# A change to a kernel

A Trainium2 kernel in Tile for eight cores. Each change is traced through the code before it is run; then its result is given, and at the end why.

## The inputs

From the reference program:

~~~python
kernel_name = 'mk_adj_preln_d4_adj_r2_9f3f6d'
~~~

The reference program's inputs, by name, type and shape, before any split over the cores:

~~~text
x: bfloat16 [8, 1024, 64]
adj: bfloat16 [1024, 1024]
L0_gnn_H: bfloat16 [1024, 64]
L0_gnn_W: bfloat16 [64, 64]
L0_gnn_W_ind: bfloat16 [64, 64]
L0_gnn_a_node: bfloat16 [64]
L0_gnn_a_gn: bfloat16 [64]
L0_gnn_a_ge: bfloat16 [64]
L0_gnn_fcW: bfloat16 [64, 128]
L0_gnn_fcb: bfloat16 [128]
L0_gnn_av: bfloat16 [128]
L1_gnn_W: bfloat16 [64, 64]
L1_gnn_a: bfloat16 [128]
L2_gnn_net_params: bfloat16 [8192]
L3_gnn_Wh: bfloat16 [8, 64, 128]
L3_gnn_bh: bfloat16 [8, 128]
L3_gnn_W_out: bfloat16 [1024, 64]
L3_gnn_b_out: bfloat16 [64]
~~~

## The kernel

This version passes the check below. Parts that the changes do not touch are left out, as marked.

~~~python
import ml_dtypes
import numpy as np
import concourse.bass as bass
import concourse.tile as tile
from concourse import mybir
from contextlib import ExitStack
F32 = mybir.dt.float32
BF = mybir.dt.bfloat16
I32 = mybir.dt.int32
I16 = mybir.dt.int16
ALU = mybir.AluOpType
ACT = mybir.ActivationFunctionType
# ... lines 13 to 17 left out
def bc(ap, n):
    return ap.unsqueeze(len(ap.shape)).broadcast_to(list(ap.shape) + [n])
def bmid(ap, n):
    return ap.unsqueeze(1).broadcast_to([ap.shape[0], n, ap.shape[1]])
def exact(tc, ins, c):
    nc = tc.nc
    V, S, G, T, D = nc.vector, nc.scalar, nc.gpsimd, nc.tensor, nc.sync
    xin, X, mine, adjT, idb, idf, wcat, fcb, fcbb = (c[k] for k in ("xin", "X", "mine", "adjT", "idb", "idf", "wcat", "fcb", "fcbb"))
    with ExitStack() as es:
        wp = es.enter_context(tc.sbuf_pool(name="xw", bufs=1))
# ... lines 28 to 43 left out
        V.tensor_copy(out=X[:], in_=xin[:])
# ... lines 45 to 66 left out
        def transp(src):
            ps = psB([64, 1024], BF)
            for t in range(8):
                T.transpose(ps[:, t * 128 : (t + 1) * 128], src[:, t, :], idb)
# ... lines 71 to 78 left out
        def adj_mul(rhs, ncol, evac):
            for tq in range(2):
# ... lines 81 to 85 left out
                evac(ps, slice(tq * 4, tq * 4 + 4))
# ... lines 87 to 90 left out
        def attend(score, vals, o):
            for t in range(8):
# ... lines 93 to 100 left out
                for tm in range(8):
                    T.transpose(ps[:, tm, :], pe[:, tm, :], idb)
                pT = sb2([128, 8, 128], BF, "pT")
                S.copy(out=pT[:], in_=ps[:])
                pso = psB([128, 64])
                for tm in range(8):
                    T.matmul(pso[:], lhsT=pT[:, tm, :], rhs=vals[:, tm, :], start=(tm == 0), stop=(tm == 7))
# ... lines 108 to 115 left out
        for t in range(8):
# ... lines 117 to 121 left out
            S.copy(out=hwi[:, t, 0:64], in_=ps[:, 66:130])
        ps = mm2(wcat[:, 65:66].broadcast_to([64, 64]), hT, 64)
        lg = sb([64, 1024], F32, "lg")
        S.copy(out=lg[:], in_=ps[:])
        V.scalar_tensor_tensor(out=lg[:], in0=lg[:], scalar=0.2, in1=lg[:], op0=ALU.mult, op1=ALU.max)
        mb = sb([64, 1024], F32, "mb")
        V.tensor_tensor(out=lg[:], in0=lg[:], in1=c["mT"], op=ALU.mult)
        V.tensor_scalar(out=mb[:], in0=c["mT"], scalar1=1.0e9, scalar2=-1.0e9, op0=ALU.mult, op1=ALU.add)
        V.tensor_tensor(out=lg[:], in0=lg[:], in1=mb[:], op=ALU.add)
        mx = sb([64, 1], F32, "mx")
        V.reduce_max(out=mx[:], in_=lg[:], axis=AX.X)
        V.tensor_scalar(out=mx[:], in0=mx[:], scalar1=-1.0, scalar2=None, op0=ALU.mult)
        al = sb([64, 1024], BF, "al")
        De = sb([64, 1], F32, "De")
        S.activation(out=al[:], in_=lg[:], func=ACT.Exp, bias=mx[:], accum_out=De[:])
        V.reciprocal(out=De[:], in_=De[:])
        ps = psB([128, 8, 64], BF)
        for t in range(8):
            T.transpose(ps[:, t, :], al[:, t * 128 : (t + 1) * 128], idb[:64, :64])
        aln = sb([128, 8, 64], BF, "aln")
        V.tensor_copy(out=aln[:], in_=ps[:])
        ps = psB([64, 64])
# ... lines 144 to 146 left out
        V.tensor_scalar(out=ha[:, 1, :], in0=ps[:], scalar1=De[:], scalar2=None, op0=ALU.mult)
        aggx = sb([64, 64], BF, "aggx")
        V.tensor_copy(out=aggx[:], in_=ha[:, 1, :])
        he = sb([64, 64], F32, "he")
        elu(ha[:, 0, :], ha[:, 1, :], he[:])
        ps = psB([64, 2, 64])
# ... lines 153 to 155 left out
        V.tensor_copy(out=haT[:], in_=ps[:])
        ps = psB([128, 64])
        T.matmul(ps[:], lhsT=c["fcW"][:], rhs=haT[:, 0, :], start=True, stop=True)
        th = sb([128, 64], BF, "th")
        S.activation(out=th[:], in_=ps[:], func=ACT.Tanh, bias=fcb[:, 0:1])
        ps = psB([64, 2])
# ... lines 162 to 164 left out
        V.tensor_copy(out=sg[:], in_=ps[:])
        ps = psB([128, 2, 64])
        for i in range(2):
            T.matmul(ps[:, i, :], lhsT=sg[:, i : i + 1].broadcast_to([64, 128]), rhs=idf[:64, :64], start=True, stop=True)
        sgb = sb([128, 2, 64], F32, "sgb")
        V.tensor_copy(out=sgb[:], in_=ps[:])
        cf = sb([128, 8, 64], F32, "cf")
        V.tensor_tensor(out=cf[:], in0=c["mk"], in1=bmid(sgb[:, 0, :], 8), op=ALU.mult)
        be = sb([128, 8, 64], F32, "be")
        V.tensor_scalar(out=be[:], in0=c["mk"], scalar1=1.0e9, scalar2=-1.0e9, op0=ALU.mult, op1=ALU.add)
        V.tensor_tensor(out=cf[:], in0=cf[:], in1=be[:], op=ALU.add)
        m8 = sb([128, 8], F32, "m8")
        V.reduce_max(out=m8[:], in_=cf[:], axis=AX.X)
        V.tensor_tensor(out=cf[:], in0=cf[:], in1=bc(m8[:], 64), op=ALU.subtract)
        S.activation(out=cf[:], in_=cf[:], func=ACT.Exp)
        V.reduce_sum(out=m8[:], in_=cf[:], axis=AX.X)
        V.reciprocal(out=m8[:], in_=m8[:])
        V.tensor_tensor(out=cf[:], in0=cf[:], in1=bc(m8[:], 64), op=ALU.mult)
        V.tensor_tensor(out=be[:], in0=bmid(sgb[:, 1, :], 8), in1=bc(gn[:], 64), op=ALU.add)
        S.activation(out=be[:], in_=be[:], func=ACT.Tanh, scale=0.5)
        V.tensor_scalar(out=be[:], in0=be[:], scalar1=0.5, scalar2=0.5, op0=ALU.mult, op1=ALU.add)
        pair = sb([128, 2, 8, 64], F32, "pair")
        V.memset(pair[:, 1], 0.0)
        for e in range(64):
            ps = psB([128, 64])
            T.matmul(ps[:], lhsT=idb[0:64, e : e + 1].broadcast_to([64, 128]), rhs=aggx[:], start=True, stop=True)
# ... lines 191 to 193 left out
            V.tensor_tensor(out=z[:], in0=hW[:], in1=bmid(ab[:], 8), op=ALU.subtract)
            V.tensor_tensor(out=z[:], in0=z[:], in1=bc(be[:, :, e], 64), op=ALU.mult)
            V.tensor_tensor(out=z[:], in0=z[:], in1=bmid(ab[:], 8), op=ALU.add)
# ... lines 197 to 207 left out
        V.tensor_copy(out=pb16[:], in_=pair[:])
# ... lines 209 to 218 left out
        V.tensor_tensor(out=ci[:], in0=s2[:, 0, :], in1=s2[:, 1, :], op=ALU.subtract)
        S.activation(out=ci[:], in_=ci[:], func=ACT.Tanh, scale=0.5)
        V.tensor_scalar(out=ci[:], in0=ci[:], scalar1=0.5, scalar2=0.5, op0=ALU.mult, op1=ALU.add)
        V.tensor_tensor(out=X[:], in0=X[:], in1=pair[:, 1], op=ALU.add)
        df = sb([128, 8, 64], F32, "df")
        V.tensor_tensor(out=df[:], in0=pair[:, 0], in1=pair[:, 1], op=ALU.subtract)
        V.tensor_tensor(out=df[:], in0=df[:], in1=bc(ci[:], 64), op=ALU.mult)
        V.tensor_tensor(out=X[:], in0=X[:], in1=df[:], op=ALU.add)
# ... lines 227 to 229 left out
        for t in range(8):
# ... lines 231 to 233 left out
            S.copy(out=wh[:, t, :], in_=ps[:, 0:64])
        ps = mm2(c["w1c"][:, 65:66].broadcast_to([64, 128]), hT)
        e2b = sb([128, 8, 128], F32, "e2b")
        S.copy(out=e2b[:].rearrange("p a b -> p (a b)"), in_=ps[:])
# ... lines 238 to 250 left out
        V.tensor_tensor(out=X[:], in0=X[:], in1=df[:], op=ALU.add)
# ... lines 252 to 268 left out
        V.tensor_copy(out=hT3[:], in_=transp(h)[:])
        h3 = sb([128, 8, 64], BF, "h3")
        V.tensor_copy(out=h3[:], in_=h[:])
# ... lines 272 to 282 left out
        for hd in range(8):
# ... lines 284 to 289 left out
            S.activation(out=catT[:, hd, :], in_=ps[:], func=ACT.Identity, bias=c["bhf"][:, hd : hd + 1])
            V.scalar_tensor_tensor(out=catT[:, hd, :], in0=catT[:, hd, :], scalar=0.01, in1=catT[:, hd, :], op0=ALU.mult, op1=ALU.max)
        h2 = sb([128, 8, 64], BF, "h2")
        ps = psB([128, 8, 64])
# ... lines 294 to 296 left out
        V.tensor_copy(out=h2[:], in_=ps[:])
        h2T = transp(h2)
        attend(scores(h2T, h2T), h2, o1)
        V.tensor_tensor(out=o1[:], in0=o1[:], in1=bmid(c["bof"][:], 8), op=ALU.add)
        V.scalar_tensor_tensor(out=o1[:], in0=o1[:], scalar=0.01, in1=o1[:], op0=ALU.mult, op1=ALU.max)
        V.tensor_tensor(out=mine[:], in0=X[:], in1=o1[:], op=ALU.add)
def kernel(tc, ins, outs):
    nc = tc.nc
    V, S, G, T, D = nc.vector, nc.scalar, nc.gpsimd, nc.tensor, nc.sync
    out = outs[0]
    with ExitStack() as es:
        cp = es.enter_context(tc.sbuf_pool(name="const", bufs=1))
        esW = es.enter_context(ExitStack())
        wp = esW.enter_context(tc.sbuf_pool(name="work", bufs=1))
# ... lines 311 to 326 left out
        S.dma_start(out=con[:], in_=c1[:, :])
        idb = con[:, 0:128]
        trib = con[:, 128:256]
        con2 = cp.tile([128, 2057], BF, name="con2")
        jdiag = con2[:, 2048:2056]
# ... lines 332 to 340 left out
        S.dma_start(out=wcat[:, 66:130], in_=ins["L0_gnn_W_ind"][:, :])
        S.dma_start(out=Hn[:], in_=ins["L0_gnn_H"].rearrange("(p t) e -> p t e", t=8))
# ... lines 343 to 347 left out
        G.dma_start(out=fcW[:], in_=ins["L0_gnn_fcW"][:, :])
        fcbb = cp.tile([128, 2], BF, name="fcbb")
        G.dma_start(out=fcbb[:, 0:1], in_=ins["L0_gnn_fcb"].rearrange("(p o) -> p o", o=1))
        G.dma_start(out=fcbb[:, 1:2], in_=ins["L0_gnn_av"].rearrange("(p o) -> p o", o=1))
# ... lines 352 to 361 left out
        bh8 = cp.tile([8, 128], BF, name="bh8")
        bo1 = cp.tile([1, 64], BF, name="bo1")
        for g2 in range(2):
            D.dma_start(out=wpad[g2 * 64 : (g2 + 1) * 64, g2], in_=ins["L3_gnn_Wh"].rearrange("h c d -> c h d"))
        D.dma_start(out=wo[:], in_=ins["L3_gnn_W_out"].rearrange("(h d) c -> d h c", h=8))
        D.dma_start(out=bh8[:], in_=ins["L3_gnn_bh"][:, :])
        D.dma_start(out=bo1[:], in_=ins["L3_gnn_b_out"].rearrange("(o c) -> o c", o=1))
        onesb = cp.tile([128, 128], BF, name="onesb")
        G.memset(onesb[:], 1.0)
        kc5 = cp.tile([128, K0 // 2], F32, name="kc5")
        for g2 in range(2):
            gr = slice(g2 * 64, g2 * 64 + 64)
            for i in range(K0 // 2):
                G.memset(kc5[gr, i : i + 1], float(2 * i + g2 + 1))
# ... lines 376 to 385 left out
        G.tensor_copy(out=idf[:], in_=idb)
        nidb = cp.tile([128, 128], BF, name="nidb")
        G.tensor_scalar(out=nidb[:], in0=idb, scalar1=-1.0, scalar2=None, op0=ALU.mult)
        zrow = cp.tile([1, 512], BF, name="zrow")
        G.memset(zrow[:], 0.0)
        X = cp.tile([128, 8, 64], F32, name="X")
        adjn_v = adjn[:].rearrange("p t (m s) -> p t s m", s=8)
        adjT = cp.tile([128, 8, 1024], BF, name="adjT")
        def center(src, dt, st=None):
            if st is None:
# ... lines 396 to 405 left out
            half_c(slice(0, 4))
            V.tensor_tensor(out=dd[:], in0=dd[:], in1=dd[:], op=ALU.mult)
            V.tensor_scalar(out=vv[:], in0=vv[:], scalar1=4.0 / 64, scalar2=4e-5, op0=ALU.mult, op1=ALU.add)
            half_c(slice(4, 8))
# ... lines 410 to 427 left out
        def norm_bound(ps, col, name):
            T.matmul(ps[:], lhsT=col.broadcast_to([64, 128]), rhs=col, start=True, stop=True)
            b = cp.tile([128, 1], F32, name=name)
            def first():
                V.tensor_scalar(out=b[:], in0=ps[:], scalar1=66.0, scalar2=None, op0=ALU.mult)
                G.tensor_tensor(out=b[:], in0=b[:], in1=half[:], op=ALU.pow)
            return b, first, lambda: V.tensor_scalar(out=b[:], in0=b[:], scalar1=-1.0, scalar2=None, op0=ALU.mult)
        def transp(pool, src, hf, o, E, relu=True):
            ps = pool([64, 512], BF)
            for i in range(4):
                T.transpose(ps[:, i * 128 : (i + 1) * 128], src[:, hf * 4 + i, :], idb)
            sl = slice(hf * 512, hf * 512 + 512)
            if E is S:
# ... lines 441 to 457 left out
        def psT(shape, dt=F32):
            return pt.tile(shape, dt, name="pst", tag="t")
        def psQ(shape, dt=F32):
            return pq.tile(shape, dt, name="psq_", tag="q")
        def adjT_mm(tm):
            ps = (psT if tm % 2 == 0 else psB)([128, 8, 128], BF)
            for t in range(8):
                T.transpose(ps[:, t, :], adjn_v[:, t, tm, :], idb)
            return ps
        def adjT_ev(tm, ps):
            (S.copy if tm % 2 == 0 else V.tensor_copy)(out=adjT[:, tm, :].rearrange("p (t n) -> p t n", t=8), in_=ps[:])
# ... lines 469 to 474 left out
        G.tensor_copy(out=wcat[:, 0:64], in_=w0[:])
        def warm(n):
            ps = psG([128, 512])
            for i in range(n):
                T.matmul(ps[:], lhsT=onesb[:], rhs=onesb[:].unsqueeze(1).broadcast_to([128, 4, 128]), start=True, stop=True)
        psw = psQ([64, 64], BF)
        T.transpose(psw[:], w0[:], idb[:64, :64])
# ... lines 482 to 485 left out
        V.tensor_copy(out=w0T[:], in_=psw[:])
        psw = psQ([64, 2])
        T.matmul(psw[:], lhsT=w0T[:], rhs=avec[:, 0:2], start=True, stop=True)
        V.tensor_copy(out=wcat[:, 64:66], in_=psw[:])
        transp(psB, xc, 1, hT, S)
        c0, c0_first, c0_neg = norm_bound(psT([128, 1]), wcat[:, 65:66], "c0")
# ... lines 492 to 495 left out
        rstd(
# ... lines 497 to 500 left out
            lambda: V.tensor_scalar(out=mk[:], in0=Hn[:].unsqueeze(2).broadcast_to([128, 8, 2, 64]), scalar1=0.0, scalar2=None, op0=ALU.is_gt),
# ... lines 502 to 510 left out
        tqs = [(slice(0, 3), 3), (slice(3, 6), 3), (slice(6, 8), 2)]
# ... lines 512 to 520 left out
        psm = [psT([128, 512], BF), psQ([128, 512], BF)]
        for c in range(2):
            for t in range(4):
                T.transpose(psm[c][:, t * 128 : (t + 1) * 128], mk[:, c * 4 + t].rearrange("p a e -> p (a e)"), idb)
            S.copy(out=mT[:, c * 512 : (c + 1) * 512], in_=psm[c][:])
        warm(1)
# ... lines 527 to 530 left out
        warm(1)
        V.scalar_tensor_tensor(out=sn[:], in0=gs[:, :, 1], scalar=0.2, in1=gs[:, :, 1], op0=ALU.mult, op1=ALU.max)
        S.activation(out=hww[:, :, 64], in_=sn[:], func=ACT.Exp, bias=c0[:])
        for (tt, n), ps in zip(tqs, pw_):
            V.tensor_tensor(out=hW[:, tt], in0=ps[:, :n, 0:64], in1=bc(y[:, tt], 64), op=ALU.mult)
            S.copy(out=hwi[:, tt, 0:64], in_=ps[:, :n, 66:130])
        V.tensor_tensor(out=hww[:, :, 0:64], in0=hW[:], in1=hww[:, :, 64:65].broadcast_to([128, 8, 64]), op=ALU.mult)
        ps = psB([128, 65])
# ... lines 539 to 541 left out
        def rank(c):
            cs = slice(c * 512, (c + 1) * 512)
# ... lines 544 to 546 left out
        warm(2)
        rank(0)
        D0 = wp.tile([128, 2], F32, name="D0")
        V.reciprocal(out=D0[:, 1:2], in_=ps[:, 64:65])
        ha = wp.tile([128, 2, 64], F32, name="ha")
        he = wp.tile([128, 64], F32, name="he")
        S.activation(out=he[:], in_=ps[:, 0:64], func=ACT.Exp, scale=D0[:, 1:2])
        S.activation(out=ha[:, 1, :], in_=ps[:, 0:64], func=ACT.Copy, scale=D0[:, 1:2])
        S.copy(out=D0[:, 0:1], in_=ps[:, 64:65])
        rank(1)
        V.tensor_scalar(out=he[:], in0=he[:], scalar1=1.0, scalar2=-1.0, op0=ALU.min, op1=ALU.add)
        V.tensor_tensor(out=ha[:, 0, :], in0=ha[:, 1, :], in1=he[:], op=ALU.max)
        for g2 in range(2):
            gr = slice(g2 * 64, g2 * 64 + 64)
            G.tensor_copy(out=aggx[gr, g2], in_=ha[gr, 1])
# ... lines 562 to 566 left out
        V.tensor_copy(out=haT[:], in_=psh[:])
        hwb = hWf[:].unsqueeze(1).broadcast_to([128, 2, 64, 8])
# ... lines 569 to 573 left out
        def slot_mm(k, ths=(0, 1)):
            if 0 in ths:
                kps[k] = psA([128, 8, 2, 64])
            for th in ths:
                hs = slice(th * 4, th * 4 + 4)
                T.matmul(kps[k][:, hs], lhsT=nidb[:], rhs=hW[:, hs].unsqueeze(2).broadcast_to([128, 4, 2, 64]), start=True, stop=False)
                for t in range(th * 4, th * 4 + 4):
                    T.matmul(kps[k][:, t].rearrange("p k f -> p (k f)"), lhsT=oh[:, k, t * 128 : (t + 1) * 128], rhs=aggx[:].rearrange("p k f -> p (k f)"), start=False, stop=(t % 4 == 3))
        def slot_ev(k):
            dk[k] = w2.tile([128, 2, 64, 8], BF, name="dk", tag="kx")
            S.copy(out=dk[k][:].rearrange("p k f t -> p t k f"), in_=kps[k][:])
        def slot_mix(k):
            bk = bmb[:, 2 * k : 2 * k + 2, :].unsqueeze(2).broadcast_to([128, 2, 64, 8])
            z[k] = w2.tile([128, 2, 64, 8], BF, name="hz", tag="hpe")
            V.tensor_tensor(out=z[k][:], in0=dk[k][:], in1=bk, op=ALU.mult)
            V.tensor_tensor(out=z[k][:], in0=z[k][:], in1=hwb, op=ALU.add)
            ez[k] = w2.tile([128, 2, 64, 8], BF, name="hez", tag="hpT")
            S.activation(out=ez[k][:], in_=z[k][:], func=ACT.Exp)
        def slot_elu(k):
            V.tensor_scalar(out=ez[k][:], in0=ez[k][:], scalar1=1.0, scalar2=-1.0, op0=ALU.min, op1=ALU.add)
            V.tensor_tensor(out=ez[k][:], in0=ez[k][:], in1=z[k][:], op=ALU.max)
            ck = cfb[:, 2 * k : 2 * k + 2, :].unsqueeze(2).broadcast_to([128, 2, 64, 8])
            ec[k] = w2.tile([128, 2, 64, 8], BF, name="hec", tag="hec")
            (V if k == L - 1 else G).tensor_tensor(out=ec[k][:], in0=ez[k][:], in1=ck, op=ALU.mult)
        def slot_sum(k):
            for i in range(2):
                T.matmul(psg[:], lhsT=idb, rhs=ec[k][:, i].rearrange("p f t -> p (f t)"), start=(k + i == 0), stop=(k + i == L))
        psb = psQ([128, 1])
        T.matmul(psb[:], lhsT=onesb[:], rhs=aab[:, 0:1], start=True, stop=True)
        pst = psB([128, 64])
        T.matmul(pst[:], lhsT=fcW[:], rhs=haT[:, 0, :], start=True, stop=True)
        th = wp.tile([128, 64], BF, name="th")
        S.activation(out=th[:], in_=pst[:], func=ACT.Tanh, bias=fcb[:, 0:1])
        for tt, n in tqs:
            S.copy(out=hWf[:, :, tt].rearrange("p f t -> p t f"), in_=hW[:, tt])
        pss = psB([128, 2])
        grs = [slice(g2 * 64, g2 * 64 + 64) for g2 in range(2)]
        for gr in grs:
            T.matmul(pss[gr, 1:2], lhsT=haT[:, 1, :], rhs=avec[:, 2:3], start=True, stop=True)
        V.tensor_scalar(out=nmx[:], in0=psb[:], scalar1=-1.0, scalar2=None, op0=ALU.mult)
        one_hot(1)
        for gr in grs:
            T.matmul(pss[gr, 0:1], lhsT=th[:], rhs=fcbb[:, 1:2], start=True, stop=True)
        slot_mm(0, (0,))
        sx = wp.tile([128, 3], BF, name="sx")
        V.tensor_copy(out=sx[:, 1:2], in_=pss[:, 1:2])
        one_hot(2)
        V.tensor_tensor(out=sx[:, 2:3], in0=pss[:, 1:2], in1=sx[:, 1:2], op=ALU.subtract)
        S.activation(out=sx[:, 0:1], in_=pss[:, 0:1], func=ACT.Exp, bias=nmx[:])
        one_hot(3)
        one_hot(4)
        psS = [psB([128, 8, L, 3]) for _ in grs]
        for i in range(L):
# ... lines 627 to 639 stand in the diff
        S.activation(out=be[:], in_=be[:], func=ACT.Tanh, scale=0.5)
        m8 = wp.tile([128, 8], F32, name="m8")
        V.reduce_sum(out=m8[:], in_=sc[:, :, :, 0], axis=AX.X)
        m8r = wp.tile([128, 8], F32, name="m8r")
        V.reciprocal(out=m8r[:], in_=m8[:])
        V.tensor_scalar(out=bmb[:].rearrange("p k t -> p t k"), in0=be[:], scalar1=-0.5, scalar2=0.5, op0=ALU.mult, op1=ALU.add)
        V.tensor_tensor(out=cfb[:].rearrange("p k t -> p t k"), in0=sc[:, :, :, 0], in1=bc(m8r[:], K0), op=ALU.mult)
        G.tensor_tensor(out=hwi[:, :, 0:64], in0=hwi[:, :, 0:64], in1=bc(y[:], 64), op=ALU.mult)
        ok = cp.tile([128, 8], F32, name="ok")
        fm = cp.tile([128, 4], F32, name="fm")
        G.memset(ok[:], 1.0)
        G.memset(fm[:], 0.0)
        lim = cp.tile([128, 2], F32, name="lim")
        G.memset(lim[:, 0:1], -float(K0))
        G.memset(lim[:, 1:2], -16.0)
        G.memset(wpad[0:64, 1], 0.0)
        G.memset(wpad[64:128, 0], 0.0)
        dsum = wp.tile([128, 8], F32, name="dsum")
        asq = wp.tile([128, 8], F32, name="asq")
        junk = wp.tile([128, 1024], BF, name="junk")
        code = wp.tile([128, 1024], BF, name="code", tag="code")
        anyb = wp.tile([128, 1024], BF, name="anyb", tag="idp")
        rkk = wp.tile([128, 1024], BF, name="rkk", tag="rkk")
        gat = wp.tile([128, 16, 1024], BF, name="gat")
        negN = wp.tile([128, 8, 1024], BF, name="negN")
        cops = {}
        def squares(ts):
            for t in ts:
                S.activation(out=junk[:], in_=adjn[:, t, :], func=ACT.Square, accum_out=asq[:, t : t + 1])
        def negs(ts):
            for t in ts:
                G.tensor_scalar(out=negN[:, t, :], in0=adjn[:, t, :], scalar1=-NEG, scalar2=NEG, op0=ALU.mult, op1=ALU.add)
        def code_mm(jh, jis):
            if jis.start == 0:
                cops[jh] = (psQ, psT)[jh]([128, 4, 128])
            for ji in jis:
                for t in range(8):
                    T.matmul(cops[jh][:, ji, :], lhsT=adjn_v[:, t, jh * 4 + ji, :], rhs=idp[:, t, :], start=(t == 0), stop=(t == 7))
            if jis.stop == 4:
                S.copy(out=code[:, jh * 512 : (jh + 1) * 512], in_=cops[jh][:].rearrange("p a b -> p (a b)"))
        def gats(E, ss):
            for s in ss:
                E.tensor_scalar(out=gat[:, s, :], in0=rkk[:], scalar1=float(s + 1), scalar2=None, op0=ALU.is_equal)
        def adj_mul(rhs, ncol, evac, lt=adjT):
            pss = []
            for tq in range(2):
# ... lines 686 to 690 left out
                if evac is None:
# ... lines 692 to 697 left out
        def ev0(ps, t0, nt):
            tt = slice(t0, t0 + nt)
# ... lines 700 to 704 left out
        for k in range(L):
            if k == 0:
                psw1, psw2 = psQ([64, 2]), psB([64, 64], BF)
                T.matmul(psw1[:], lhsT=w1[:], rhs=a1[:], start=True, stop=True)
                T.transpose(psw2[:], w1[:], idb[:64, :64])
            if k == 1:
                nT, nT_first, nT_neg = norm_bound(psQ([128, 1]), w1c[:, 65:66], "nT")
            if k + 1 < L:
                slot_ev(k + 1)
                tps = [adjT_mm(2 * k), adjT_mm(2 * k + 1)]
            if k + 2 < L:
                slot_mm(k + 2)
# ... lines 717 to 748 left out
        V.tensor_copy(out=pair[:, 1, 0:4], in_=pgv[:, 0:4])
        S.copy(out=pair[:, 1, 4:8], in_=pgv[:, 4:8])
        pTs_ = [w2.tile([64, 1024], BF, name=f"pT{i}", tag="hT") for i in range(2)]
        transp(psQ, pair[:, 0], 0, pTs_[0], S, False)
# ... lines 753 to 755 left out
        transp(psQ, pair[:, 1], 1, pTs_[1], V, False)
        G.tensor_tensor(out=X[:], in0=xin[:], in1=pair[:, 1], op=ALU.add)
# ... lines 758 to 763 left out
        bhf = cp.tile([128, 8], F32, name="bhf")
        bhb = cp.tile([128, 8], BF, name="bhb")
        cbo = cp.tile([128, 1], F32, name="cbo")
        bof = cp.tile([128, 64], F32, name="bof")
        for i in range(2):
            for c in range(2):
                cs = slice(c * 512, (c + 1) * 512)
# ... lines 771 to 773 left out
        V.tensor_scalar(out=anyb[:], in0=code[:], scalar1=1.0, scalar2=None, op0=ALU.min)
        df = wp.tile([128, 8, 64], F32, name="df", tag="s2b")
        V.tensor_tensor(out=df[:], in0=pair[:, 0], in1=pair[:, 1], op=ALU.subtract)
        V.tensor_scalar(out=df[:], in0=df[:], scalar1=0.5, scalar2=None, op0=ALU.mult)
        V.tensor_tensor(out=X[:], in0=X[:], in1=df[:], op=ALU.add)
# ... lines 779 to 781 left out
        ps = psT([128, 8])
        for t in range(8):
            for i in range(2):
                T.matmul(ps[:, t : t + 1], lhsT=thp[:, i, t * 128 : (t + 1) * 128], rhs=fcbb[:, 1:2] if i == 0 else aab[:, 1:2], start=(i == 0), stop=(i == 1))
        warm(7)
        ci = wp.tile([128, 8], F32, name="ci")
        S.activation(out=ci[:], in_=ps[:], func=ACT.Tanh, scale=0.5)
        for c in range(2):
            cs = slice(c * 512, (c + 1) * 512)
            V.scalar_tensor_tensor(out=rkk[:, cs], in0=psr[:, c], scalar=1.0, in1=anyb[:, cs], op0=ALU.add, op1=ALU.mult)
        hf = slice(5, 8)
        G.tensor_tensor(out=df[:, hf], in0=df[:, hf], in1=bc(ci[:, hf], 64), op=ALU.mult)
        G.tensor_tensor(out=X[:, hf], in0=X[:, hf], in1=df[:, hf], op=ALU.add)
        hf = slice(0, 5)
        V.tensor_tensor(out=df[:, hf], in0=df[:, hf], in1=bc(ci[:, hf], 64), op=ALU.mult)
        V.tensor_tensor(out=X[:, hf], in0=X[:, hf], in1=df[:, hf], op=ALU.add)
        xc, y, rstd = center(X, BF)
        negs(range(3, 8))
        hT = w2.tile([64, 1024], BF, name="hT1", tag="hT")
        transp(psB, xc, 0, hT, S)
        transp(psB, xc, 1, hT, S)
        rstd()
        whn = cp.tile([128, 8, 65], BF, name="whn")
        ev = cp.tile([128, 8, 2], F32, name="ev")
        pws = []
        for tq in range(2):
            ps = psB([128, 4, 66])
            for i in range(4):
                t = tq * 4 + i
                T.matmul(ps[:, i, :], lhsT=hT[:, t * 128 : (t + 1) * 128], rhs=w1c[:], start=True, stop=True)
            V.tensor_tensor(out=ev[:, tq * 4 : tq * 4 + 4, :], in0=ps[:, :, 64:66], in1=bc(y[:, tq * 4 : tq * 4 + 4], 2), op=ALU.mult)
            pws.append(ps)
        Rn = cp.tile([128, 8], BF, name="Rn")
        S.activation(out=Rn[:], in_=ev[:, :, 0], func=ACT.Exp, scale=-0.8, bias=nTs[:, 0:1])
        Bj = wp.tile([128, 2, 8], F32, name="Bj")
        S.activation(out=Bj[:, 1, :], in_=ev[:, :, 1], func=ACT.Exp, scale=0.2, bias=nTs[:, 1:2])
        S.activation(out=Bj[:, 0, :], in_=ev[:, :, 1], func=ACT.Exp, scale=0.8, bias=nTs[:, 0:1])
        yB = wp.tile([128, 8], F32, name="yB")
        V.tensor_tensor(out=yB[:], in0=y[:], in1=Bj[:, 1, :], op=ALU.mult)
        S.copy(out=whn[:, :, 64], in_=Bj[:, 1, :])
        def whn_mul(tq):
            tt = slice(tq * 4, tq * 4 + 4)
            V.tensor_tensor(out=whn[:, tt, 0:64], in0=pws[tq][:, :, 0:64], in1=bc(yB[:, tt], 64), op=ALU.mult)
        Ar = wp.tile([128, 8, 512], BF, name="Ar", tag="k8")[:, 0:2]
        for hf in range(2):
            ps = psT([128, 512]) if hf == 0 else psQ([128, 512])
            for t in range(4):
                T.matmul(ps[:, t * 128 : (t + 1) * 128], lhsT=Rn[:, hf * 4 + t : hf * 4 + t + 1].broadcast_to([128, 128]), rhs=idb, start=True, stop=True)
# ... lines 830 to 836 stand in the diff
            S.activation(out=tg[:], in_=rkk[:], func=ACT.Abs, bias=gb[:, s : s + 1])
            S.activation(out=gat[:, s, :], in_=tg[:], func=ACT.Relu, scale=-1.0, bias=1.0)
        neg1 = cp.tile([128, 1], F32, name="neg1")
        G.memset(neg1[:], -1.0)
        S.activation(out=X[:], in_=X[:], func=ACT.Identity, bias=neg1[:])
        Pm = wp.tile([128, 8, 1024], BF, name="Pm", tag="p20")
        psP = [psB([128, 4, 65]) for _ in range(2)]
        for q in range(2):
            T.matmul(psP[q][:].rearrange("p a b -> p (a b)"), lhsT=onesb[0:1, :], rhs=zrow[:, 0:260], start=True, stop=False)
        for tm in range(8):
            V.tensor_scalar(out=Pm[:, tm, :], in0=Ar.rearrange("p a b -> p (a b)"), scalar1=Bj[:, 0, tm : tm + 1], scalar2=None, op0=ALU.max)
            if tm == 2:
                whn_mul(1)
            E = G if tm in (0, 1, 2) else V
            E.tensor_tensor(out=Pm[:, tm, :], in0=Pm[:, tm, :], in1=adjT[:, tm, :], op=ALU.mult)
        def acc(tm):
            for t in range(8):
                T.matmul(psP[t // 4][:, t % 4, :], lhsT=Pm[:, tm, t * 128 : (t + 1) * 128], rhs=whn[:, tm, :], start=False, stop=(tm == 2 and t % 4 == 3))
        wT = wp.tile([128, 8, 128], BF, name="wT")
        psw = psQ([128, 8, 128], BF)
        for hd in range(8):
            for g2 in range(2):
# ... lines 859 to 864 stand in the diff
        psw = psT([128, 8, 64])
        for hd in range(8):
            T.matmul(psw[:, hd, :], lhsT=wT[:, hd, :], rhs=wT[:, hd, 0:64], start=True, stop=True)
        for g2 in range(2):
            S.activation(out=Gbd[g2 * 64 : (g2 + 1) * 64, :, g2, :], in_=psw[g2 * 64 : (g2 + 1) * 64], func=ACT.Copy, scale=-1.0)
        acc(4)
        psw = psQ([128, 8, 64])
        for hd in range(8):
            T.matmul(psw[:, hd, :], lhsT=wT[:, hd, :], rhs=wo[:, hd, :], start=True, stop=True)
        for g2 in range(2):
# ... lines 875 to 889 stand in the diff
        warm(14)
        gats(V, range(3, 4))
        o1 = wp.tile([128, 8, 64], F32, name="o1")
        ez1 = wp.tile([128, 8, 64], F32, name="ez1", tag="s2b")
        D1 = wp.tile([128, 8], F32, name="D1")
        dmn = wp.tile([128, 8], F32, name="dmn")
        st2 = w2.tile([128, 8, 6], F32, name="ln_st", tag="ln_st")
        for tq in range(2):
            tt = slice(tq * 4, tq * 4 + 4)
            V.reciprocal(out=dg[:, tt], in_=psP[tq][:, :, 64])
            V.tensor_tensor(out=o1[:, tt, :], in0=psP[tq][:, :, 0:64], in1=bc(dg[:, tt], 64), op=ALU.mult)
            S.activation(out=ez1[:, tt, :], in_=o1[:, tt, :], func=ACT.Exp)
        for tq in range(2):
            tt = slice(tq * 4, tq * 4 + 4)
            V.scalar_tensor_tensor(out=X[:, tt, :], in0=o1[:, tt, :], scalar=0.0, in1=X[:, tt, :], op0=ALU.max, op1=ALU.add)
        for tq in range(2):
            tt = slice(tq * 4, tq * 4 + 4)
# ... lines 907 to 928 stand in the diff
        transp(psB, xc, 1, zT, S)
        warm(2)
        rstd()
        zw = w2.tile([128, 8, 64], BF, name="zw", tag="zw")
        for tq in range(2):
            ps = psB([128, 4, 64])
            for i in range(4):
                t = tq * 4 + i
                T.matmul(ps[:, i, :], lhsT=zT[:, t * 128 : (t + 1) * 128], rhs=w2g[:, 0, :], start=True, stop=True)
# ... lines 938 to 944 stand in the diff
        G.tensor_copy(out=wo2[:, :, 1, :], in_=wo[:])
        Si = wp.tile([128, 8, 16, 8], BF, name="Si")
        G.tensor_copy(out=Si[:], in_=idb.rearrange("p (g i) -> p i g", i=8).unsqueeze(3).broadcast_to([128, 8, 16, 8]))
        pwr = cp.tile([128, 1], I16, name="pwr")
        G.tensor_copy(out=pwr[:], in_=con2[:, 2056:2057])
        def evz(ps, t0, nt):
            if t0 == 0:
                S.activation(out=zn[:, 0:4], in_=ps[:], func=ACT.Relu)
            else:
                V.tensor_scalar(out=zn[:, 4:8], in0=ps[:], scalar1=0.0, scalar2=None, op0=ALU.max)
        adj_mul(zw, 64, evz)
        zT = w2.tile([64, 1024], BF, name="zT2", tag="hT")
        transp(psB, zn, 0, zT, S, False)
        transp(psB, zn, 1, zT, V, False)
        zw = w2.tile([128, 8, 64], BF, name="zw", tag="zw")
        for tq in range(2):
            ps = psB([128, 4, 64])
            for i in range(4):
                t = tq * 4 + i
                T.matmul(ps[:, i, :], lhsT=zT[:, t * 128 : (t + 1) * 128], rhs=w2g[:, 1, :], start=True, stop=True)
            tt = slice(tq * 4, tq * 4 + 4)
            if tq == 0:
                S.copy(out=zw[:, tt], in_=ps[:])
# ... lines 968 to 984 stand in the diff
        for hd in range(8):
            for g2 in range(2):
# ... lines 987 to 998 stand in the diff
        Qbd = qq.rearrange("p (q g h t) -> p q g h t", q=64, g=2, h=8)
        qz = qq.rearrange("p (q g r) -> p q g r", q=64, g=2)
        G.memset(qz[0:64, :, 1, :], 0.0)
        G.memset(qz[64:128, :, 0, :], 0.0)
        esA.close()
        esB = ExitStack()
        pk = esB.enter_context(tc.psum_pool(name="pk", bufs=2))
        pS = esB.enter_context(tc.psum_pool(name="pS", bufs=2))
        pN = esB.enter_context(tc.psum_pool(name="pN", bufs=1))
        pT = esB.enter_context(tc.psum_pool(name="pT", bufs=1))
        pU = esB.enter_context(tc.psum_pool(name="pU", bufs=1))
        p2 = esB.enter_context(tc.psum_pool(name="p2", bufs=1))
        order = ExitStack()
        order.enter_context(tc.manual_schedule(engines={ET.PE, ET.DVE, ET.Activation}))
        hT = w2.tile([128, 8, 64], BF, name="hT3", tag="hT")
        for hf, pool, tag in ((0, pT, "t"), (1, p2, "h2")):
            ps = pool.tile([128, 4, 64], BF, name="psT", tag=tag)
            for t in range(4):
                for g2 in range(2):
                    gs_ = slice(g2 * 64, g2 * 64 + 64)
                    T.transpose(ps[gs_, t, :], h[gs_, hf * 4 + t, :], idb[gs_, gs_])
            if hf == 0:
                S.copy(out=hT[:, 0:4], in_=ps[:])
            else:
# ... lines 1023 to 1035 stand in the diff
                for i in range(4):
                    T.matmul(mps[c][:, i], lhsT=Si[:, c * 4 + i].rearrange("p g t -> p (g t)"), rhs=kc[:], start=True, stop=True)
                S.copy(out=kb[:, c * 4 : c * 4 + 4], in_=mps[c][:])
        def mask2():
            for c in range(2):
                cs = slice(c * 4, c * 4 + 4)
                V.tensor_tensor(out=kb[:, cs], in0=kb[:, cs], in1=pwr[:].unsqueeze(2).broadcast_to([128, 4, 128]), op=ALU.bitwise_and)
                V.tensor_scalar(out=MB[:, cs], in0=kb[:, cs], scalar1=0.0, scalar2=-NEG, op0=ALU.is_equal, op1=ALU.mult)
        def q_mm(pool, tag, qh, hp):
            ps = pool.tile([128, 2, 8, 32], F32, name="psq", tag=tag)
            for i in range(2):
                T.matmul(ps[:, i], lhsT=Gbd[:, 2 * hp + i].rearrange("p a c -> p (a c)"), rhs=hT[:, :, qh * 32 : qh * 32 + 32], start=True, stop=True)
            return ps
        def q_ev(ps, qh, hp):
            qs, hs = slice(qh * 32, qh * 32 + 32), slice(2 * hp, 2 * hp + 2)
# ... lines 1051 to 1057 stand in the diff
                mask1()
        mask2()
        order.close()
        UT = wp.tile([128, 32, 2, 8, 8], BF, name="UT", tag="k8")
        gv = gat[:].rearrange("m s (j g q) -> m j g s q", j=8, g=2)
        rmx = cp.tile([128, 64], F32, name="rmx")
        ph2l = []
        h2T = cp.tile([64, 1024], BF, name="h2T")
        h2v = h2T[:].rearrange("c (t g q pp) -> c pp q g t", t=8, g=2, pp=2)
        def cat_in(v, hd, pool, tag):
            ps = pool.tile([128, 2, 2, 128], F32, name="psc", tag=tag)
            for i in range(2):
                for pp in range(2):
                    T.matmul(ps[:, i, pp], lhsT=wpad[:, pp, hd + i, :], rhs=UT[:, v * 8 : v * 8 + 8, :, hd + i, :], start=True, stop=True)
            return ps
        def cat_relu(ps, hd, E):
            ct = w2.tile([128, 2, 2, 128], BF, name="ct", tag="ct")
            for i in range(2):
                if E is V:
                    V.tensor_scalar(out=ct[:, i], in0=ps[:, i], scalar1=bhf[:, hd + i : hd + i + 1], scalar2=0.0, op0=ALU.add, op1=ALU.max)
                else:
                    S.activation(out=ct[:, i], in_=ps[:, i], func=ACT.Relu, bias=bhf[:, hd + i : hd + i + 1])
            return ct
        def cat_out(v, hd, ct):
            if not ph2l:
                ph2l.append(p2.tile([128, 512], F32, name="ph2", tag="h2"))
            po = ph2l[0][:, v * 128 : v * 128 + 128]
            for i in range(2):
                T.matmul(po, lhsT=Mp[:, hd + i].rearrange("p a c -> p (a c)"), rhs=UT[:, v * 8 : v * 8 + 8, :, hd + i, :], start=(hd + i == 0), stop=False)
                for pp in range(2):
                    T.matmul(po, lhsT=wo2[:, hd + i, 1 - pp : 3 - pp].rearrange("p a c -> p (a c)"), rhs=ct[:, i, pp], start=False, stop=(hd + i == 7 and pp == 1))
            if hd == 6:
                pv = po.rearrange("c (q g t) -> c q g t", q=8, g=2)
                S.activation(out=h2v[:, 0, v * 8 : v * 8 + 8], in_=pv[0:64], func=ACT.Identity, scale=0.99, bias=cbo[0:64])
                V.tensor_scalar(out=h2v[:, 1, v * 8 : v * 8 + 8], in0=pv[64:128], scalar1=0.99, scalar2=cbo[64:128], op0=ALU.mult, op1=ALU.add)
        kxs, kns, pes, pTl, kps = {}, {}, {}, {}, {}
        def gather(B, hf, out=True):
            if hf == 0:
                kxs[B] = w2.tile([128, 8, 128], BF, name="kx", tag="kx")
            q0 = B * 8 + hf * 4
            ps = pk.tile([128, 8, 16, 4], F32, name="psk", tag="k")
            for j in range(8):
                for g2 in range(2):
                    T.matmul(ps[g2 * 64 : (g2 + 1) * 64, j], lhsT=h[:, j, :], rhs=gv[:, j, g2, :, q0 : q0 + 4], start=True, stop=True)
            kps[B, hf] = ps
            if out:
                gather_out(B, hf)
        def gather_out(B, hf):
            S.copy(out=kxs[B][:, hf * 4 : hf * 4 + 4].rearrange("p q (s j) -> p q s j", j=8), in_=kps[B, hf][:].rearrange("p j s q -> p q s j"))
        def score(B, hf):
            ps = pS.tile([128, 4, 128], F32, name="pss", tag="s")
            T.matmul(ps[:], lhsT=sel[:, B], rhs=MB[:, hf * 4 : hf * 4 + 4, :], start=True, stop=False)
            for ii in range(4):
                i = hf * 4 + ii
                T.matmul(ps[:, ii, :], lhsT=Qbd[:, B * 8 + i].rearrange("p g h t -> p (g h t)"), rhs=kxs[B][:, i, :], start=False, stop=(ii == 3))
            V.tensor_reduce(out=rmx[:, B * 8 + hf * 4 : B * 8 + hf * 4 + 4], in_=ps[:], axis=AX.X, op=ALU.min)
            return ps
        def expo(B, hf, ps):
            if hf == 0:
                pes[B] = w2.tile([128, 8, 128], BF, name="hpe", tag="hpe")
                Dhs[B] = w2.tile([128, 2, 8], F32, name="Dh", tag="Dh")
            for ii in range(4):
                i = hf * 4 + ii
                S.activation(out=pes[B][:, i], in_=ps[:, ii], func=ACT.Exp, scale=-1.0, bias=rmx[:, B * 8 + i : B * 8 + i + 1], accum_out=Dhs[B][:, 0, i : i + 1])
        def normal(B, hf):
            hs = slice(hf * 4, hf * 4 + 4)
            V.reciprocal(out=Dhs[B][:, 1, hs], in_=Dhs[B][:, 0, hs])
            G.tensor_tensor(out=pes[B][:, hs], in0=pes[B][:, hs], in1=bc(Dhs[B][:, 1, hs], 128), op=ALU.mult)
        def flip(B, hf):
            if hf == 0:
                psTs[B] = pT.tile([128, 8, 128], BF, name="pst", tag="t")
            for i in range(hf * 4, hf * 4 + 4):
                T.transpose(psTs[B][:, i, :], pes[B][:, i, :], idb)
        def attend(B):
            psu = pU.tile([128, 4, 2, 64], F32, name="psu", tag="u")
            for i in range(8):
                for g2 in range(2):
                    T.matmul(psu[(i % 2) * 64 : (i % 2) * 64 + 64, i // 2, g2, :], lhsT=kns[B][:, i, g2, :], rhs=pTl[B][:, i, g2 * 64 : (g2 + 1) * 64], start=True, stop=True)
            V.tensor_copy(out=UT[:, B * 4 : B * 4 + 4].rearrange("p q g h t -> p (q g h t)"), in_=psu[:].rearrange("p q g r -> p (q g r)"))
        Dhs, psTs = {}, {}
        with tc.manual_schedule(engines={ET.PE, ET.DVE, ET.Activation}):
            gather(0, 0)
            gather(0, 1)
            late = None
            for B in range(9):
                v, c0 = (B - 3) // 2, 0 if B % 2 else 4
# ... lines 1144 to 1151 stand in the diff
                    cat_out(*late)
                    late = None
                if B >= 3:
                    ct = cat_relu(cat_in(v, c0, pk, "k"), c0, S)
                if B < 7:
                    gather(B + 1, 0, False)
                if B < 8:
                    pss.append(score(B, 1))
                if B > 0:
                    flip(B - 1, 0)
                if B < 8:
                    psn = pN.tile([128, 8, 128], BF, name="psn", tag="n")
                    for i in range(8):
                        T.transpose(psn[:, i, :], kxs[B][:, i, :], idb)
                    kns[B] = w2.tile([128, 8, 2, 64], BF, name="kxn", tag="kxn")
                    V.tensor_copy(out=kns[B][:].rearrange("p q g f -> p q (g f)"), in_=psn[:])
                    expo(B, 0, pss[0])
                    normal(B, 0)
                if B < 7:
                    gather_out(B + 1, 0)
                if B > 0:
                    flip(B - 1, 1)
                    pTl[B - 1] = w2.tile([128, 8, 128], BF, name="hpT", tag="hpT")
                    V.tensor_copy(out=pTl[B - 1][:], in_=psTs[B - 1][:])
                if B < 7:
                    gather(B + 1, 1)
                if B >= 3:
                    cat_out(v, c0, ct)
                    late = (v, c0 + 2, cat_relu(cat_in(v, c0 + 2, pk, "k"), c0 + 2, V))
                if B > 0:
                    attend(B - 1)
                if B < 8:
                    expo(B, 1, pss[1])
            cat_out(*late)
            cps = [cat_in(3, 0, pS, "s"), cat_in(3, 2, pS, "s"), cat_in(3, 4, pk, "k")]
            ct = cat_relu(cps[0], 0, V)
            ct2 = cat_relu(cps[1], 2, S)
            cat_out(3, 0, ct)
            cps.append(cat_in(3, 6, pS, "s"))
            cat_out(3, 2, ct2)
            ct = cat_relu(cps[2], 4, V)
            ct2 = cat_relu(cps[3], 6, S)
            cat_out(3, 4, ct)
            cat_out(3, 6, ct2)
# ... lines 1196 to 1199 left out
        pT = esD.enter_context(tc.psum_pool(name="pT2", bufs=2))
        pU = esD.enter_context(tc.psum_pool(name="pU2", bufs=2))
        h2 = cp.tile([128, 8, 65], BF, name="h2")
        G.memset(h2[:, :, 64:65], 1.0)
        ps = pU.tile([128, 8, 64], BF, name="psh", tag="u")
        for t in range(8):
            T.transpose(ps[:, t, :], h2T[:, t * 128 : (t + 1) * 128], idb[:64, :64])
        V.tensor_tensor(out=h2[:, :, 0:64], in0=ps[:], in1=bmid(bof[:], 8), op=ALU.add)
# ... lines 1208 to 1211 left out
        for t in range(8):
# ... lines 1213 to 1220 left out
            psT_ = pT.tile([128, 8, 128], BF, name="pst2", tag="t")
            for tm in range(8):
                T.transpose(psT_[:, tm, :], pe[:, tm, :], idb)
            pTs = w2.tile([128, 8, 128], BF, name="opT", tag="hpT")
            if t in (1, 3, 6):
                S.copy(out=pTs[:], in_=psT_[:])
# ... lines 1227 to 1230 left out
            for tm in range(8):
                T.matmul(pso[:, t % 4, :], lhsT=pTs[:, tm, :], rhs=h2[:, tm, :], start=(tm == 0), stop=(tm == 7))
            if t % 4 == 3:
                tt = slice(t - 3, t + 1)
# ... lines 1235 to 1265 left out
        with tc.If(flag != 0, preferred_fallthrough_block=False):
            exact(tc, ins, dict(xin=xin, X=X, mine=mine, adjT=adjT, idb=idb, idf=idf, wcat=wcat, avec=avec, fcW=fcW, fcbb=fcbb, fcb=fcb, mk=mk[:, :, 0, :], mT=mT[0:64], w1c=w1c, w2g=w2g, w3=wpad[0:64, 0], wo=wo, Gt=Gbd[0:64, :, 0], bhf=bhf, bof=bof))
# ... lines 1268 to 1273 left out
~~~

## The check

Each version is built for the chip and then run in the instruction-level simulator with its race detector on. The run must end, and the outputs must be finite and agree with the reference within bounds. A version can fail by a data race, a semaphore race, a deadlock, NaN or inf, wrong values, a read of memory that it has not written, or a refusal by the build. The simulator fills memory that was never written with NaN and refuses most reads of bytes that still belong to an earlier tile. Tile gives a tile its slot at its first write; tiles of one tag take their slots in the order in which the code first writes them, while other ready work may be reordered; a deadlock over slots is found when the kernel is built. The race detector takes semaphore waits and drains, with what follows from them, as order. Queue order serves between TensorE's matmuls and transposes, except in the row-tile case below; on another engine it does not order a compute instruction's write after an earlier compute instruction's read, whatever the distance. It also counts as data races, when nothing orders them, two engines on one PSUM bank and 32-partition quadrant, reads included; two matmuls from different row tiles of one tiling mode into one bank and quadrant; and two Pool instructions in which different Q7 cores both read or both write the same 16 partitions, the cores being counted from each operand's start partition. A wait on an engine's compute instruction covers its earlier compute instructions. Most reads of SBUF or PSUM bytes last written under another tensor's name are refused, padding included.

## Change 1, to the kernel above

~~~diff
--- before.py
+++ after.py
@@ -627,13 +627,13 @@
             for g2, gr in enumerate(grs):
                 for t in range(8):
                     T.matmul(psS[g2][:, t, i, :], lhsT=oh[gr, i, t * 128 : (t + 1) * 128], rhs=sx[gr, :], start=True, stop=True)
-        slot_mm(0, (1,))
-        slot_ev(0)
-        slot_mm(1)
         sc = wp.tile([128, 8, K0, 3], F32, name="sc")
         scv = sc[:].rearrange("p t (i g) c -> p t i g c", g=2)
         V.tensor_copy(out=scv[:, :, :, 0], in_=psS[0][:])
         S.copy(out=scv[:, :, :, 1], in_=psS[1][:])
+        slot_mm(0, (1,))
+        slot_ev(0)
+        slot_mm(1)
         be = wp.tile([128, 8, K0], F32, name="be")
         V.tensor_tensor(out=be[:], in0=sc[:, :, :, 1], in1=bc(gs[:, :, 0], K0), op=ALU.add)
         V.tensor_tensor(out=be[:], in0=be[:], in1=sc[:, :, :, 2], op=ALU.add)
@@ -830,7 +830,7 @@
             if hf == 0:
                 whn_mul(0)
             (S.copy if hf == 0 else V.tensor_copy)(out=Ar[:, hf], in_=ps[:])
-        tg = wp.tile([128, 1024], BF, name="tg")
+        tg = wp.tile([128, 1024], BF, name="tg", tag="tg")
         gb = cp.tile([128, 3], F32, name="gb")
         def gat_act(s):
             G.memset(gb[:, s : s + 1], -float(s + 1))
@@ -859,6 +859,7 @@
                 T.transpose(psw[:, hd, g2 * 64 : (g2 + 1) * 64], wpad[0:64, 0, hd, :], idb[:64, :64])
         S.copy(out=wT[:], in_=psw[:])
         warm(4)
+        gat_act(0)
         acc(3)
         warm(1)
         acc(0)
@@ -875,15 +876,6 @@
             S.activation(out=Mp[g2 * 64 : (g2 + 1) * 64, :, g2, :], in_=psw[g2 * 64 : (g2 + 1) * 64], func=ACT.Copy, scale=0.01 / 0.99)
         acc(5)
         acc(1)
-        psw = psT([128, 8], BF)
-        T.transpose(psw[:], bh8[:], idb[:8, :8])
-        S.copy(out=bhf[:], in_=psw[:])
-        S.copy(out=bhb[:], in_=psw[:])
-        psw = psQ([128, 64])
-        T.matmul(psw[:], lhsT=onesb[0:1, :], rhs=bo1[:], start=True, stop=True)
-        S.copy(out=bof[:], in_=psw[:])
-        gat_act(0)
-        gat_act(1)
         acc(6)
         acc(7)
         acc(2)
@@ -907,22 +899,34 @@
             V.scalar_tensor_tensor(out=X[:, tt, :], in0=ez1[:, tt, :], scalar=1.0, in1=X[:, tt, :], op0=ALU.min, op1=ALU.add)
             for t in range(tq * 4, tq * 4 + 4):
                 V.bn_stats(out=st2[:, t, :], in_=X[:, t, :])
+        psw = psT([128, 8], BF)
+        T.transpose(psw[:], bh8[:], idb[:8, :8])
+        S.copy(out=bhf[:], in_=psw[:])
+        S.copy(out=bhb[:], in_=psw[:])
+        psw = psQ([128, 64])
+        T.matmul(psw[:], lhsT=onesb[0:1, :], rhs=bo1[:], start=True, stop=True)
+        S.copy(out=bof[:], in_=psw[:])
         gkv = gat[:].rearrange("m s (j g) -> m g (s j)", j=8)
         cdv = code[:].rearrange("m (j g) -> m g j", j=8)
         wjm = wp.tile([128, 128, 8], BF, name="wjm", tag="idp")
-        wjs = {"g": 0}
-        def wj(n):
-            for g in range(wjs["g"], wjs["g"] + n):
-                gh, gi = g // 64, g % 64
-                if gi == 0:
-                    wjs[gh] = (psQ, psT)[gh]([128, 64, 8])
-                T.matmul(wjs[gh][:, gi, :], lhsT=gkv[:, g], rhs=cdv[:, g], start=True, stop=True)
-            wjs["g"] += n
-        def wj_ev(gh):
-            S.copy(out=wjm[:, gh * 64 : gh * 64 + 64, :], in_=wjs[gh][:])
-            G.tensor_tensor(out=wjm[:, gh * 64 : gh * 64 + 64, :], in0=wjm[:, gh * 64 : gh * 64 + 64, :], in1=bmid(jdiag, 64), op=ALU.mult)
+        wjs = {}
+        def wj(n, ps=None, first=0):
+            wjs["ps"] = psQ([128, 2, 32, 8]) if ps is None else ps
+            for g2 in range(2):
+                for gi in range(32):
+                    g = g2 * 64 + first * 8 + gi
+                    T.matmul(wjs["ps"][:, g2, gi, :], lhsT=gkv[:, g], rhs=cdv[:, g], start=True, stop=True)
+        wjv = wjm[:].rearrange("k (a b) j -> k a b j", a=2)
+        def wj_ev(E=None, first=0):
+            o = wjv[:, :, first * 8 : first * 8 + 32]
+            jb = jdiag.unsqueeze(1).unsqueeze(1).broadcast_to([128, 2, 32, 8])
+            if E is V:
+                V.tensor_tensor(out=o, in0=wjs["ps"][:], in1=jb, op=ALU.mult)
+            else:
+                S.copy(out=o, in_=wjs["ps"][:])
+                G.tensor_tensor(out=o, in0=o, in1=jb, op=ALU.mult)
+        gat_act(1)
         gat_act(2)
-        squares(range(0, 1))
         xc, y, rstd = center(X, BF, st2)
         zT = w2.tile([64, 1024], BF, name="hT2", tag="hT")
         transp(psB, xc, 0, zT, S)
@@ -938,7 +942,7 @@
             tt = slice(tq * 4, tq * 4 + 4)
             V.tensor_tensor(out=zw[:, tt], in0=ps[:], in1=bc(y[:, tt], 64), op=ALU.mult)
         warm(2)
-        squares(range(1, 4))
+        squares(range(0, 3))
         zn = w2.tile([128, 8, 64], BF, name="zn", tag="zw")
         gats(V, range(4, 10))
         G.memset(wo2[:], 0.0)
@@ -968,17 +972,15 @@
             else:
                 V.tensor_copy(out=zw[:, tt], in_=ps[:])
         gats(V, range(10, 16))
-        squares(range(4, 8))
+        squares(range(3, 7))
         def ev2(ps, t0, nt):
             V.scalar_tensor_tensor(out=X[:, t0 : t0 + nt, :], in0=ps[:], scalar=0.0, in1=X[:, t0 : t0 + nt, :], op0=ALU.max, op1=ALU.add)
         adj_mul(zw, 64, ev2)
         V.reciprocal(out=D1[:], in_=dg[:])
-        def wj_half():
-            for n in (11, 11, 11, 11, 10, 10):
-                wj(n)
-                warm(1)
-        wj_half()
-        wj_ev(0)
+        wj(64)
+        wj_ev()
+        warm(5)
+        squares(range(7, 8))
         S.activation(out=junk[:], in_=rk[:], func=ACT.Relu, bias=lim[:, 0:1], accum_out=fm[:, 0:1])
         S.activation(out=junk[:], in_=rkk[:], func=ACT.Relu, bias=lim[:, 1:2], accum_out=fm[:, 1:2])
         psw = psB([128, 1])
@@ -987,12 +989,10 @@
                 T.matmul(psw[:], lhsT=wo2[:, hd, g2 : g2 + 2].rearrange("p a c -> p (a c)"), rhs=bhb[:, hd : hd + 1], start=(hd == 0 and g2 == 0), stop=(hd == 7 and g2 == 1))
         S.activation(out=cbo[:], in_=psw[:], func=ACT.Copy, scale=0.01)
         xc, y, rstd = center(X, F32)
-        wj_half()
         rstd()
         h = w2.tile([128, 8, 64], BF, name="ln_h", tag="ln_h")
         for hf in (slice(0, 4), slice(4, 8)):
             V.scalar_tensor_tensor(out=h[:, hf], in0=xc[:, hf], scalar=0.0, in1=bc(y[:, hf], 64), op0=ALU.max, op1=ALU.mult)
-        V.tensor_tensor(out=wjm[:, 64:128, :], in0=wjs[1][:], in1=bmid(jdiag, 64), op=ALU.mult)
         order.close()
         qq = wp.tile([128, 8, 1024], BF, name="qq", tag="p20")
         qq = qq[:].rearrange("p a b -> p (a b)")
@@ -1023,13 +1023,18 @@
                 V.tensor_copy(out=hT[:, 4:8], in_=ps[:])
         MB = wp.tile([128, 8, 128], BF, name="MB")
         kc = wp.tile([128, 128], BF, name="kc")
-        kb = wp.tile([128, 8, 128], I16, name="kb", tag="code")
+        G.memset(kc[:], 0.0)
+        kb = wp.tile([128, 8, 128], I16, name="kb", tag="tg")
         mps = {}
-        def mask0():
-            ps = pT.tile([128, 128], F32, name="psc", tag="t")
-            for j in range(8):
-                T.matmul(ps[:], lhsT=wjm[:, :, j], rhs=idb, start=(j == 0), stop=(j == 7))
-            S.copy(out=kc[:], in_=ps[:])
+        def mask0(pool, tag, first):
+            ps = pool.tile([128, 128], F32, name="psc", tag=tag)
+            for g2 in range(2):
+                gr = slice(g2 * 64 + first * 8, g2 * 64 + first * 8 + 32)
+                for j in range(8):
+                    T.matmul(ps[gr], lhsT=wjm[:, gr, j], rhs=idb, start=(j == 0), stop=(j == 7))
+            for g2 in range(2):
+                gr = slice(g2 * 64 + first * 8, g2 * 64 + first * 8 + 32)
+                S.copy(out=kc[gr], in_=ps[gr])
         def mask1():
             for c in range(2):
                 mps[c] = pk.tile([128, 4, 128], F32, name="psm", tag="k")
@@ -1051,7 +1056,7 @@
             S.copy(out=Qbd[0:64, qs, 0, hs, :], in_=ps[0:64].rearrange("p h t q -> p q h t"))
             V.tensor_copy(out=Qbd[64:128, qs, 1, hs, :], in_=ps[64:128].rearrange("p h t q -> p q h t"))
         qps = [q_mm(*a, 0, hp) for hp, a in enumerate([(pS, "s"), (pS, "s"), (pU, "u"), (pN, "n")])]
-        mask0()
+        mask0(p2, "h2", 0)
         for hp in range(4):
             q_ev(qps[hp], 0, hp)
             if hp == 1:
@@ -1144,8 +1149,15 @@
                 if B < 8:
                     pss = [score(B, 0)]
                 if B < 3:
-                    for hp in ((0, 1), (2,), (3,))[B]:
+                    for hp in ((0, 1, 2), (3,), ())[B]:
                         q_ev(q_mm(p2, "h2", 1, hp), 1, hp)
+                if B == 1:
+                    wj(64, p2.tile([128, 2, 32, 8], F32, name="pwj", tag="h2"), 4)
+                    wj_ev(V, 4)
+                if B == 2:
+                    mask0(p2, "h2", 4)
+                    mask1()
+                    mask2()
                 if B > 0:
                     normal(B - 1, 1)
                 if late:
~~~

### Trace

1. Hunks in order.
 - 627: moves `slot_mm(0, (1,))`, `slot_ev(0)`, `slot_mm(1)` behind the two `sc` evacuations (psA, psB, tag "kx").
 - 830: gives `tg` the tag "tg".
 - 859, 875: `gat_act(0)` moves up; the `bhf`/`bhb`/`bof` block and `gat_act(1)` leave their place.
 - 907: that block returns here; `wj` and `wj_ev` become halves by `first`, in one PSUM tile; `gat_act(1)` now precedes `gat_act(2)`.
 - 938 to 987: `squares` is re-split; one `wj(64)` and `wj_ev()` replace the two half passes.
 - 1023: memset of `kc`; `kb` goes from tag "code" to "tg"; `mask0` writes 32-partition quadrants.
 - 1051: `mask0(p2, "h2", 0)`.
 - 1144: q work is redistributed; the second `wj` runs at B=1, the second masks at B=2.

2. Hunk 627. Can the new order hold a slot in a circle? `psS` are two psB tiles and the slot work uses psA. ScalarE now copies `psS[1]` first, which waits only on the `psS` matmuls, already ahead on TensorE. `slot_ev(0)` then frees `kps[0]`, and `slot_mm(1)` keeps its place behind it. No circle: each wait points backwards.

3. `squares`. The ranges are now 0..2, 3..6 and 7, so all eight columns of `asq` are written once. The last call still stands in front of `order.close()`. Closed.

4. `gat_act`. Does an input come too late for index 0? `rkk` is written by the `scalar_tensor_tensor` over `psr`, well before; `gb` column 0 is memset inside the function; `tg` has its tile line above. Index 3 comes from `gats(V, range(3, 4))`, 4..9 and 10..15 from the later `gats`, 1 and 2 from the calls before `center`. So `gat[:, 0..15]` is complete in code order before `wj(64)`.

5. The `bhf` block. `bhb` is read by the `cbo` matmul, `bhf` in `cat_relu` and `bof` after the loop; all come later. The psT and psQ tiles are each evacuated by ScalarE before the next psQ allocation, `wj(64)`.

6. First half of `wj`. For g2=0, `g` runs 0..31; for g2=1, 64..95. The tile `[128, 2, 32, 8]` F32 is 512 words, one 2 KiB bank, as the old `[128, 64, 8]` was. Each matmul has start=True on its own eight columns. By the Trainium skill's PSUM page, a start clears bits and not data, so earlier columns survive. `wj_ev()` writes `wjv[:, :, 0:32]`, which is columns 0..31 and 64..95 of `wjm`; shapes on both sides are [128, 2, 32, 8], and `jb` is broadcast to the same. The Pool multiply reads and writes SBUF only, all from partition 0.

7. `mask0(..., 0)`: `gr` is 0..31, then 64..95. `lhsT=wjm[:, gr, j]` is 128 by 32, `rhs=idb` gives N=128, output `ps[gr]`. Are these columns written? By step 6, exactly those. With first=4 they are 32..63 and 96..127. Is an output starting at 96 legal? The Trainium skill's TensorE page places column tiles at 0/32/64/96, and 32 rows fit there. Contraction uses all 128 rows, so there are no differing row tiles. Each quadrant has its own start at j=0 and stop at j=7. The ScalarE copies read only the quadrants written.

8. `kc` rows 32..63 and 96..127 before the second half. `G.memset(kc[:], 0.0)` stands before `mask0`, so the K=128 matmuls `rhs=kc[:]` read zeros there, not NaN. `kb` becomes 0, the AND gives 0, `is_equal` gives 1 times `-NEG`: finite.

9. Do these provisional rows reach a score? `Si[p, i, g, t]` is `idb[p, g*8+i]`, so `MB[(g,t), i]` holds `kc` row g*8+i. A score for B needs rows g2*64+B*8+i. For B=0 these are 0..7 and 64..71; for B=3, 24..31 and 88..95; all in the first half. B=4 needs 32..39 and 96..103. The definition of `sel` is left out; read as choosing the group of its B, it gives the provisional rows weight zero. The second masks come at B=2, before `score(4, 0)`, and recompute the early rows from unchanged `kc`, so `score(2, 1)` and `score(3, ·)` see the same values.

10. Second half of `wj` at B=1. Are `code` and `gat` still there? Formerly `kb` shared tag "code", first written in `mask1`; now it shares "tg". `tg` was last read by `gat_act(2)`, so `kb` can take its slot. Both are 1024 two-byte elements, 2048 bytes, so the space is equal. `code` is not given up through `kb`, and `gat` is also read by `gather`. `wj(…, 4)` takes g=32..63 and 96..127; `wj_ev(V, 4)` writes `wjv[:, :, 32:64]`: the complement. VectorE has one PSUM input, `jb` being SBUF, which is allowed.

11. p2 tag "h2", one slot. In order: hT half 1, first `mask0`, q_mm hp 0, 1, 2 at B=0, hp 3 and `pwj` at B=1, second `mask0` at B=2, then `ph2l` at B=3. Each tile's evacuation is queued straight after its matmuls, on ScalarE or VectorE, before the next tile. At B=0 ScalarE reaches `q_ev` before `expo(0, 0)`, so the third q_mm is not blocked. `ph2l` stays held, but nothing asks for "h2" in p2 after it.

12. pk tag "k", two slots, at B=2. `gather(2, 0)` and `gather(2, 1)` had their `gather_out` queued in trip B=1. `mask1` takes both slots and ScalarE copies both out before `gather(3, 0, False)`. The three engines run in code order: TensorE waits on ScalarE for `kc`, ScalarE on TensorE for `mps`, VectorE on ScalarE for `kb`. `score(2, 1)` follows `mask2` in all queues. No circle.

13. Rewrites of live buffers: `kc` after the first `mps` matmuls, `kb` after the first `mask2`, `MB` after `score(2, 0)`. These are a write after a read across engines, and each goes through the same tile, whose accesses Tile tracks and waits on. `Qbd` for q 32..63 is complete at B=1, before its first reader at B=4.

14. Weighing: the riskiest new access is the recomputation of `MB` in mid-loop, with `kc` half zero beforehand. It is closed by the memset, the quadrant-to-B map of step 9 and Tile's tracked waits. The unseen definition of `sel` remains a small doubt. The forecast is that the version runs to the end with matching outputs.

Verdict before the run: it passes the check (chance of passing: 85 in 100).

### Result

The version passed the check.

## Why change 1 passed

A near version deadlocked:

~~~text
concourse.bass_interp.DeadlockException: Deadlock detected!
Tile psk_1701 (needed by I-1702, InstMatmult from kernel.py::1106) is waiting for a slot of tag 'k' of pool 'pk' (bufs=2); all of that tag's slots are held by psm_1674, psm_1680.
Tile kb_1638 (needed by I-1679, InstTensorCopy from kernel.py::1043) is waiting for a slot of tag 'code' of pool 'work' (bufs=1); all of that tag's slots are held by code_499.
If the tiles on a line above must be live at the same time, raise bufs= for their tag or give some of them another tag.
[cut]
~~~

From that version to this one:

~~~diff
--- before.py
+++ after.py
@@ -831,5 +831,5 @@
                 whn_mul(0)
             (S.copy if hf == 0 else V.tensor_copy)(out=Ar[:, hf], in_=ps[:])
-        tg = wp.tile([128, 1024], BF, name="tg")
+        tg = wp.tile([128, 1024], BF, name="tg", tag="tg")
         gb = cp.tile([128, 3], F32, name="gb")
         def gat_act(s):
@@ -1025,5 +1025,5 @@
         kc = wp.tile([128, 128], BF, name="kc")
         G.memset(kc[:], 0.0)
-        kb = wp.tile([128, 8, 128], I16, name="kb", tag="code")
+        kb = wp.tile([128, 8, 128], I16, name="kb", tag="tg")
         mps = {}
         def mask0(pool, tag, first):
~~~

The place that could most easily have broken is the slot of `kb`. The change moves the second `wj(64, ..., 4)` into the loop at B=1, and its matmuls read `code` through `cdv`. The first `mask1()` stands before the loop and writes `kb`.

In the near version `kb` had `tag="code"` in pool 'work' with one slot. The message says `kb_1638` waits for that slot, held by `code_499`. `code` still has a reader further on in code order, so its slot is released only after that reader.

`mask1` fills both slots of tag 'k' in `pk` (`psm_1674`, `psm_1680`). They are freed only by the copies into `kb`, so `psk_1701`, a tile that only `gather` makes, waits as well. `manual_schedule` names TensorE (`ET.PE`), and the reported deadlock agrees that the later `wj` does not pass that `gather` and so does not release `code`: a circle.

The passing version gives `kb` `tag="tg"`. The last reader of `tg` is in `gat_act(2)`, ahead of the first `mask1`, and both tiles are 2048 bytes per partition. That a tile waits while all slots of its tag are held comes from the message; that a slot is released only after all accesses of its holder is how Tile makes its releases.

On a chip. No chip run of this version is shown, and a pass in the simulator leaves that open.

The trace in hindsight. Step 10 decided it: it asks whether `code` is still there and finds that `kb` takes the slot of `tg`, last read by `gat_act(2)`. Step 12 rules out a circle over tag "k" at B=2 only; it does not examine the first `mask1`, where the near version locked, or name the dependence on `kb`'s slot.

Step 11 holds in the printed code: the four `q_mm` calls stand before `mask0`, and each "h2" tile that it lists before `ph2l` is copied out straight after its own matmuls or transposes.

Step 9 rested on the left-out `sel`; the pass settles that the result agrees.

To carry over. When a reader of a tile moves later, past the first write of another tile of the same tag, check that the tag has a slot for both or that the later tile has taken a tag whose last reader comes earlier.
